# A change to a kernel

A Trainium2 kernel in raw Bass. Each change is traced through the code before it is run; then its result is given, and at the end why.

## The inputs

From the reference program:

~~~python
kernel_name = 'mk_adj_preln_d2_adj_r2_4ad4a1'
~~~

The reference program's inputs, by name, type and shape:

~~~text
x: float32 [16, 512, 384]
adj: float32 [16, 512, 512]
L0_gnn_Wl: float32 [2, 384, 384]
L0_gnn_bl: float32 [2, 384]
L0_gnn_Ws: float32 [2, 384, 384]
L0_gnn_bs: float32 [2, 384]
L0_gnn_Wr: float32 [2, 384, 384]
L0_gnn_br: float32 [2, 384]
L0_gnn_ln_w: float32 [2, 384]
L0_gnn_ln_b: float32 [2, 384]
L1_gnn_W_left: float32 [2, 384, 384]
L1_gnn_W_right: float32 [2, 384, 384]
L1_gnn_W_lin: float32 [2, 384, 384]
L1_gnn_b_lin: float32 [2, 384]
L1_gnn_ln_a: float32 [2, 384]
L1_gnn_ln_b: float32 [2, 384]
~~~

## The kernel

This version passes the check below. Parts that the changes do not touch are left out, as marked.

~~~python
from contextlib import ExitStack
import concourse.bass as bass
from concourse import mybir
ALU = mybir.AluOpType
ACT = mybir.ActivationFunctionType
AX_X = mybir.AxisListType.X
F32 = mybir.dt.float32
F32R = mybir.dt.float32r
P = 128
LAYERS = 4
NORM_EPS, ATT_EPS, SOFT_EPS, EXP_EPS = 1e-5, 1e-10, 1e-12, 1e-3
MIN_COLS = 256
def sections(last):
    out = []
    for l in range(LAYERS):
        ahead = l == LAYERS - 1
        out += [("E", 0, l)] + [("N", 1, 1), ("Z", 1, 1)] * (l == 2) + [("F", 0, l)] + [("X", 1, 0)] * (l == 0)
        out += [("H", 0, l)] + [("Z", 1, 0)] * (l == 0) + [("D", 0, l), ("T", 1, l), ("K", 0, l)] + [("R", 0, l)] * (l % 2)
        out += [("E", 1, l), ("F", 1, l)] + [("X", 0, 0), ("Z", 0, 0)] * (ahead and not last) + [("N", 0, 1)] * (l == 1) + [("H", 1, l)] + [("Z", 0, 1)] * (l == 1) + [("D", 1, l)]
        out += [("T", 0, (l + 1) % LAYERS)] * (not (ahead and last)) + [("K", 1, l)] + [("R", 1, l)] * (l % 2)
    return out
AHEAD = [("X", 0, 0), ("Z", 0, 0), ("T", 0, 0)]
SOFT, EXPL, BOTH = (0, 1), (2, 3), (0, 1, 2, 3)
BESIDE = {(0, 0): (1, 0), (1, 1): (0, 1), (1, LAYERS - 1): (0, 0)}
class Signal:
    def __init__(self, ctx, nc, name, keys, step=1, ahead=0):
        self.sem = ctx.enter_context(nc.semaphore(name))
        self.index = {k: n for n, k in enumerate(keys)}
        assert len(self.index) == len(keys)
        self.turn, self.step, self.ahead = len(keys), step, ahead
    def credit(self, eng):
        if self.turn > self.ahead:
            eng.sem_inc(self.sem, (self.turn - self.ahead) * self.step)
    def at(self, it, key, back=0):
        return (it + 1) * (self.turn * self.step) + (self.index[key] + 1 - back) * self.step
def program(nc, x, adj, adj_t, wl, bl, ws, bs, wr, br, ln_w, ln_b, w_left, w_right, w_lin, b_lin, ln_a, ln_b2, norm_t, out):
    G, S, D = x.shape
    NT, NC, PAIRS = S // P, D // P, G // 2
    DX = D + 2
    SCALE = float(D) ** -0.5
    LOOP, LAST = sections(False), sections(True)
    HALVES = [slice(0, NT // 2), slice(NT // 2, NT)]
    AFTER = 4
    DIAG = NT
    def keys(section, layers, n, loop=LOOP):
        return [(b, l, i) for s, b, l in loop if s == section and l in layers for i in range(n)]
    def jobs_of(s, b, l):
        soft = l in SOFT
        if s == "T":
            return [("T", b, l, c) for c in range(NC)]
        if s == "E" and soft:
            return [("U", b, l, t) for t in range(NT)]
        if s == "E":
            return [("M", b, l, i) for i in range(2 * NC)]
        if s == "F" and soft:
            return [("V", b, l, i) for i in range(2 * NT)]
        if s == "F":
            return [("V", b, l, 0)] + [(k, b, l, t) for t in range(NT) for k in ("UL", "UR")]
        if s == "H" and soft:
            return [("HS", b, l, t) for t in range(NT)]
        if s == "H":
            return [("V", b, l, t) for t in range(1, NT)]
        if s == "D":
            return [("D", b, l, i) for i in range(NT + 1) if soft]
        if s == "K":
            return [("C", b, l, t) for t in range(NT)]
        return []
    jobs = [j for s in LOOP for j in jobs_of(*s)]
    bank_of = {j: n % 8 for n, j in enumerate(jobs)}
    def occupants(order):
        held, before = {}, {}
        for turn in (0, 1):
            for j in [j for s in (LOOP if turn == 0 else order) for j in jobs_of(*s)]:
                before[j] = held.get(bank_of[j])
                held[bank_of[j]] = (j, turn)
        return {j: (k[0], 1 - k[1]) for j, k in before.items() if k}
    V_KEYS = [(b, l, i) for k, b, l, i in jobs if k == "V"]
    with ExitStack() as ctx:
        def sb(name, shape, dt=F32):
            return ctx.enter_context(nc.sbuf_tensor(name, shape, dt))
        def signal(name, k, step=1, ahead=0):
            return Signal(ctx, nc, name, k, step, ahead)
        bank = [ctx.enter_context(nc.psum_tensor(f"bank{i}", [P, 512], F32)) for i in range(8)]
        xs = [sb(f"x{b}", [P, NT, D]) for b in range(2)]
        adjs = [sb(f"adj{b}", [P, NT, S]) for b in range(2)]
        adjt = [sb(f"adjT{b}", [P, NT, S]) for b in range(2)]
        hthi = [sb(f"hThi{b}", [P, NC, S], F32R) for b in range(2)]
        htlo = [sb(f"hTlo{b}", [P, NC, S], F32R) for b in range(2)]
        HRING = 2
# ... lines 90 to 103 left out
        RING = 2
# ... lines 105 to 117 left out
        diag_scratch = sb("diag_scratch", [P, P])
        mv = sb("mv", [P, 2, LAYERS, NT, 2])
        vecs = {k: sb(k, [P, 2, LAYERS, NT]) for k in
                ("rmax", "nmax", "esum", "dsum", "diag", "den", "rec", "rec2", "va", "vb", "root", "rs", "off")}
        xmv = sb("xmv", [P, 2, 2, NT, 2])
        xvec = {k: sb("x" + k, [P, 2, 2, NT]) for k in ("va", "root", "off")}
        x_in = [[signal(f"x_in{b}_{h}", ["x"], 16, 1) for h in range(2)] for b in range(2)]
        adj_in = [signal(f"adj_in{b}", ["a"], 16, 1) for b in range(2)]
        adjt_in = [signal(f"adjT_in{b}", ["a"], 16, 1) for b in range(2)]
        w_in = [signal(f"w_in{s}", [1, 2, 3, 0], 16, 1) for s in range(3)]
        bias_in = [signal(f"bias_in{s}", [1, 2, 3, 0] if s == 2 else [1, 0], 16, 1) for s in range(3)]
        gb_in = signal("gb_in", [1, 3], 32)
        gbt_in = ctx.enter_context(nc.semaphore("gbT_in"))
        stored = [signal(f"stored{b}", ["o"], 32) for b in range(2)]
        full = {k: signal("full_" + k, [(b, l, i) for kk, b, l, i in jobs if kk == k], 1, NC * (k == "T"))
                for k in ("T", "U", "M", "V", "HS", "D", "C", "UL", "UR")}
        row1_done = signal("row1_done", keys("E", SOFT, 1))
        masks_done = ctx.enter_context(nc.semaphore("masks_done"))
        mask_step = ctx.enter_context(nc.semaphore("mask_step"))
        const_done = ctx.enter_context(nc.semaphore("const_done"))
        relu_done = signal("relu_done", keys("T", BOTH, NC), 1, NC)
        hthi_done = signal("hThi_done", keys("T", BOTH, NC), 1, NC)
        htlo_done = signal("hTlo_done", keys("T", BOTH, NC), 1, NC)
        max_done = signal("max_done", keys("E", SOFT, NT))
        nmax_done = signal("nmax_done", keys("E", SOFT, NT))
        above_done = signal("above_done", keys("E", SOFT, 2))
        exp_done = signal("exp_done", keys("F", BOTH, NT))
        masked_done = signal("masked_done", keys("F", SOFT, NT))
        diag_done = signal("diag_done", keys("H", SOFT, NT))
        upper_done = signal("upper_done", keys("F", SOFT, NT))
        lower_done = signal("lower_done", keys("H", SOFT, NT))
        den_done = signal("den_done", keys("H", SOFT, 1))
        rec_done = signal("rec_done", keys("H", SOFT, 1))
        rec2_done = signal("rec2_done", keys("H", SOFT, 1))
        biased_done = signal("biased_done", V_KEYS)
        vhi_done = signal("vhi_done", V_KEYS)
        vlo_done = signal("vlo_done", V_KEYS)
        hs_done = signal("hs_done", keys("H", SOFT, NT))
        dhi_done = signal("dhi_done", keys("D", SOFT, NT + 1))
        dlo_done = signal("dlo_done", keys("D", SOFT, NT + 1))
        mhi_done = signal("mhi_done", keys("E", EXPL, 2 * NC))
        mlo_done = signal("mlo_done", keys("E", EXPL, 2 * NC))
        adjr_done = signal("adjR_done", keys("E", (2,), 1))
        adjl_done = signal("adjL_done", keys("E", EXPL, 1))
        adjl2_done = signal("adjL2_done", keys("E", EXPL, 1))
        right_done = signal("right_done", keys("F", EXPL, NT))
        left_done = signal("left_done", keys("F", EXPL, NT))
        scores_done = signal("scores_done", keys("F", EXPL, NT))
        weighted_done = signal("weighted_done", keys("F", EXPL, NT))
        ahi_done = signal("ahi_done", keys("F", EXPL, NT))
        alo_done = signal("alo_done", keys("F", EXPL, NT))
# ... lines 169 to 179 left out
        off_done = signal("off_done", keys("K", BOTH, 1))
        norm_done = signal("norm_done", keys("K", BOTH, NT))
        gain_done = signal("gain_done", keys("R", BOTH, NT))
        affine_done = signal("affine_done", keys("R", BOTH, NT))
        resid_done = signal("resid_done", keys("R", BOTH, NT))
        x_keys = [(b, 0 if s == "X" else 1, t) for s, b, l in LOOP if s in "XN" for t in range(NT)]
        x_one = [(b, 0 if s == "X" else 1) for s, b, l in LOOP if s in "XN"]
        z_one = [(b, ph) for s, b, ph in LOOP if s == "Z"]
        xstats_done = signal("xstats_done", x_keys, 1, NT)
        xaggr_done = signal("xaggr_done", x_keys, 1, NT)
        xva_done = signal("xva_done", x_one, 1, 1)
        xroot_done = signal("xroot_done", x_one, 1, 1)
        xoff_done = signal("xoff_done", z_one, 1, 1)
        xnorm_done = signal("xnorm_done", [(b, ph, t) for b, ph in z_one for t in range(NT)], 1, NT)
        whi_done = [signal(f"whi_done{s}", [1, 2, 3, 0], 1, 1) for s in range(3)]
        wlo_done = [signal(f"wlo_done{s}", [1, 2, 3, 0], 1, 1) for s in range(3)]
        empties = {"T": relu_done, "U": exp_done, "M": mlo_done, "V": biased_done, "HS": hs_done,
                   "D": dlo_done, "UL": left_done, "UR": right_done}
        def w_turn(it, l):
            return it - (l == 0)
        def h_turn(it, b, l):
            return it - ((b, l) == (0, 0))
        def turns(eng, run, own, split_w=None):
            for s in own:
                s.credit(eng)
            for s in AHEAD:
                run(*s, -1, None)
            if split_w:
                for s in range(3):
                    split_w(s, 0, -1)
            with eng.Fori(0, PAIRS - 1) as it:
                for s in LOOP:
                    run(*s, it, False)
            for s in LAST:
                run(*s, PAIRS - 1, True)
        def inlined(b, ph, last):
            return last is not None and (b, ph) in BESIDE.values()
        def beside_of(s, b, l, last):
            return BESIDE.get((b, l)) if s in "FH" and not (last and l == LAYERS - 1) else None
        block = ctx.enter_context(nc.Block())
        @block.sync
        def _(sp):
            w_dram = lambda s, l: ((wl, wr, ws) if l < 2 else (w_left, w_right, w_lin))[s][l % 2].rearrange("(c p) o -> p c o", p=P)
            b_dram = lambda s, l: ((bl, br, bs) if l < 2 else (None, None, b_lin))[s][l % 2:l % 2 + 1, :].partition_broadcast(P)
            def load_w(s, l, it):
                sp.dma_start(wraw[:, s], w_dram(s, l)).then_inc(w_in[s].sem, 16)
            def load_bias(s, l):
                sp.dma_start(bias[:, s, :], b_dram(s, l)).then_inc(bias_in[s].sem, 16)
            def load_x(b, pair, h):
                rows = x[pair * 2 + b].rearrange("(t p) d -> p t d", p=P)
                sp.dma_start(xs[b][:, HALVES[h], :], rows[:, HALVES[h], :]).then_inc(x_in[b][h].sem, 16)
            def load_adj(b, pair):
                sp.dma_start(adjs[b][:, :, :], adj[pair * 2 + b].rearrange("(t p) s -> p t s", p=P)).then_inc(adj_in[b].sem, 16)
            def load_adjt(b, pair):
                sp.dma_start(adjt[b][:, :, :], adj_t[pair * 2 + b].rearrange("(t p) s -> p t s", p=P)).then_inc(adjt_in[b].sem, 16)
# ... lines 235 to 238 left out
            sp.dma_start(gbt[:, :, :, :], norm_t).then_inc(gbt_in, 16)
            load_adj(0, 0)
            for s in range(3):
                load_w(s, 0, -1)
                load_bias(s, 0)
            for h in range(2):
                load_x(1, 0, h)
            load_adj(1, 0)
            load_adjt(0, 0)
            load_adjt(1, 0)
            def run(s, b, l, it, last):
                nxt = (l + 1) % LAYERS
                if s == "E" and b == 0 and l in (0, 2):
                    prev = it - (l == 0)
                    sp.wait_ge(affine_done.sem, affine_done.at(prev, (1, 3 if l == 0 else 1, NT - 1)))
                    g_, b_ = (ln_w, ln_b) if l == 0 else (ln_a, ln_b2)
                    sp.dma_start(gb[:, 0, :], g_[1:2, :].partition_broadcast(P)).then_inc(gb_in.sem, 16)
                    sp.dma_start(gb[:, 1, :], b_[1:2, :].partition_broadcast(P)).then_inc(gb_in.sem, 16)
                if s == "F" and b == 0:
                    for w in range(3):
                        sp.wait_ge(whi_done[w].sem, whi_done[w].at(w_turn(it, l), l))
                        sp.wait_ge(wlo_done[w].sem, wlo_done[w].at(w_turn(it, l), l))
                        load_w(w, nxt, it)
                if s == "H" and b == 1:
                    if l in SOFT:
                        sp.wait_ge(hs_done.sem, hs_done.at(it, (1, l, NT - 1)))
                    else:
                        sp.wait_ge(biased_done.sem, biased_done.at(it, (1, l, NT - 1)))
                    for w in range(3):
                        if w == 2 or nxt in SOFT:
                            load_bias(w, nxt)
                if s == "R" and l == LAYERS - 1:
                    rows = out[it * 2 + b].rearrange("(t p) d -> p t d", p=P)
                    for h, tiles in enumerate(HALVES):
                        sp.wait_ge(resid_done.sem, resid_done.at(it, (b, l, tiles.stop - 1)))
                        sp.dma_start(rows[:, tiles, :], n[:, tiles, :]).then_inc(stored[b].sem, 16)
                        if not last:
                            load_x(b, it + 1, h)
                    if not last:
                        load_adj(b, it + 1)
                        load_adjt(b, it + 1)
            with sp.Fori(0, PAIRS - 1) as it:
                for s in LOOP:
                    run(*s, it, False)
            for s in LAST:
                run(*s, PAIRS - 1, True)
            for b in range(2):
                sp.wait_ge(stored[b].sem, stored[b].at(PAIRS - 1, "o"))
        @block.tensor
        def _(pe):
            before = {False: occupants(LOOP), True: occupants(LAST)}
            def open_bank(job, it, last):
                if last is not None:
                    (k, b, l, i), turn = before[last][job]
                    s = empties[k] if k != "C" else ctx_done if l in SOFT else ectx_done
                    if not (k == "M" and job[0] in ("UL", "UR")):
                        pe.wait_ge(s.sem, s.at(it - turn, (b, l, i)))
                return bank[bank_of[job]]
            def split_product(dst, terms, ready=None):
                total = 3 * len(terms)
                k = 0
                for n, (shi, slo, rhi, rlo) in enumerate(terms):
                    if ready:
                        ready(n)
                    for a, c in ((shi, rhi), (shi, rlo), (slo, rhi)):
                        ins = pe.matmul(dst, a, c, start=(k == 0), stop=(k == total - 1))
                        k += 1
                return ins
            def wait_h(b, l, it):
                pe.wait_ge(hthi_done.sem, hthi_done.at(h_turn(it, b, l), (b, l, NC - 1)))
                pe.wait_ge(htlo_done.sem, htlo_done.at(h_turn(it, b, l), (b, l, NC - 1)))
            def wait_w(s, l, it):
                pe.wait_ge(whi_done[s].sem, whi_done[s].at(w_turn(it, l), l))
                pe.wait_ge(wlo_done[s].sem, wlo_done[s].at(w_turn(it, l), l))
            def rows_times_w(job, b, t, s, it, last):
                dst = open_bank(job, it, last)
                cols = slice(t * P, (t + 1) * P)
                split_product(dst[:, 0:D], [(hthi[b][:, c, cols], htlo[b][:, c, cols], whi[:, s, c, :], wlo[:, s, c, :])
                                            for c in range(NC)]).then_inc(full[job[0]].sem, 1)
            def complete_scores(b, l, it):
                pe.wait_ge(above_done.sem, above_done.at(it, (b, l, 1)))
                for t in range(1, NT):
                    dst = bank[bank_of[("U", b, l, t)]]
                    for j in range(min(t, NT - 2)):
                        ins = pe.transpose(dst[:, j * P:(j + 1) * P], (upper, lower)[j][:, t - 1 - j, :], ident[:, :])
                    ins.then_inc(full["U"].sem, 1)
            def run(s, b, l, it, last):
                soft = l in SOFT
                for job in jobs_of(s, b, l):
                    kind, _, _, i = job
                    if kind == "T":
                        if l in (0, 2):
                            pe.wait_ge(xnorm_done.sem, xnorm_done.at(it, (b, l // 2, NT - 1)))
                        else:
                            pe.wait_ge(norm_done.sem, norm_done.at(it, (b, l - 1, NT - 1)))
                        dst = open_bank(job, it, last)
                        for t in range(NT):
                            ins = pe.transpose(dst[:, t * P:(t + 1) * P], n[:, t, i * P:(i + 1) * P], ident[:, :])
                        ins.then_inc(full["T"].sem, 1)
                    if kind == "U":
                        if i == 0:
# ... lines 340 to 345 left out
                        if i == 0:
                            ins.then_inc(full["U"].sem, 1)
                        if i == 1:
                            ins.then_inc(row1_done.sem, 1)
                    if kind == "M":
                        side, oc = divmod(i, NC)
# ... lines 352 to 357 left out
                        split_product(dst[:, :], [(whi[:, side, c, cols], wlo[:, side, c, cols], hthi[b][:, c, :], htlo[b][:, c, :])
                                                  for c in range(NC)]).then_inc(full["M"].sem, 1)
                    if kind == "V":
                        side, t = divmod(i, NT) if soft else (2, i)
# ... lines 362 to 370 left out
                    if kind in ("UL", "UR"):
                        side = int(kind == "UR")
                        if i == 0:
                            pe.wait_ge(mhi_done.sem, mhi_done.at(it, (b, l, (side + 1) * NC - 1)))
                            pe.wait_ge(mlo_done.sem, mlo_done.at(it, (b, l, (side + 1) * NC - 1)))
                        cols = slice(i * P, (i + 1) * P)
                        to = slice(0, max((i + 1) * P, MIN_COLS)) if side == 0 else slice(min(i * P, S - MIN_COLS), S)
                        dst = open_bank(job, it, last)
                        split_product(dst[:, to], [(mhi[:, side * NC + c, cols], mlo[:, side * NC + c, cols],
                                                    hthi[b][:, c, to], htlo[b][:, c, to])
                                                   for c in range(NC)]).then_inc(full[kind].sem, 1)
                    if kind == "D":
                        if i == 0:
                            pe.wait_ge(masked_done.sem, masked_done.at(it, (b, l, NT - 1)))
                            pe.wait_ge(upper_done.sem, upper_done.at(it, (b, l, NT - 1)))
                        if i == DIAG:
                            pe.wait_ge(lower_done.sem, lower_done.at(it, (b, l, NT - 1)))
                        dst = open_bank(job, it, last)
                        for t in range(NT):
                            src = lower[:, t, :] if i == DIAG else upper[:, t, :] if t == i else e[:, t, i * P:(i + 1) * P]
                            ins = pe.transpose(dst[:, t * P:(t + 1) * P], src, ident[:, :])
                        ins.then_inc(full["D"].sem, 1)
                    if kind == "C" and soft:
                        cols = slice(i * P, (i + 1) * P)
                        dst = open_bank(job, it, last)
                        pairs = [(j, j) for j in range(i, NT)] + [(DIAG, NT + i)] + [(j, NT + j) for j in range(i)]
                        def parts_ready(k):
                            a = pairs[k][0]
                            pe.wait_ge(dhi_done.sem, dhi_done.at(it, (b, l, a)))
                            pe.wait_ge(dlo_done.sem, dlo_done.at(it, (b, l, a)))
                            if k == 0:
                                pe.wait_ge(vhi_done.sem, vhi_done.at(it, (b, l, 2 * NT - 1)))
                                pe.wait_ge(vlo_done.sem, vlo_done.at(it, (b, l, 2 * NT - 1)))
                        split_product(dst[:, 0:D], [(athi[:, a, cols], atlo[:, a, cols], vhi[:, v, :], vlo[:, v, :])
                                                    for a, v in pairs], parts_ready if i == 0 else None).then_inc(full["C"].sem, 1)
                    if kind == "C" and not soft:
                        cols = slice(i * P, (i + 1) * P)
                        dst = open_bank(job, it, last)
                        def rows_ready(j):
                            pe.wait_ge(ahi_done.sem, ahi_done.at(it, (b, l, j)))
                            pe.wait_ge(alo_done.sem, alo_done.at(it, (b, l, j)))
                            pe.wait_ge(vhi_done.sem, vhi_done.at(it, (b, l, j)))
                            pe.wait_ge(vlo_done.sem, vlo_done.at(it, (b, l, j)))
                        split_product(dst[:, 0:DX], [(athi[:, j, cols], atlo[:, j, cols], linhi[:, j, :], linlo[:, j, :])
                                                     for j in range(NT)], rows_ready if i == 0 else None).then_inc(full["C"].sem, 1)
            pe.wait_ge(masks_done, 3)
            pe.wait_ge(const_done, 3)
            turns(pe, run, [*full.values(), row1_done])
        def source_of(kind, b, l, i):
            return bank[bank_of[(kind, b, l, i)]]
        @block.scalar
        def _(act):
            def split_w(s, l, it):
                act.wait_ge(w_in[s].sem, w_in[s].at(it, l))
                act.activation(whi[:, s], wraw[:, s], ACT.Copy).then_inc(whi_done[s].sem, 1)
            def value_hi(b, l, i, it):
                dst = vhi[:, i, :] if l in SOFT else linhi[:, i, 0:D]
                act.wait_ge(biased_done.sem, biased_done.at(it, (b, l, i)))
                act.activation(dst, biased[:, biased_done.index[(b, l, i)] % RING, :], ACT.Copy).then_inc(vhi_done.sem, 1)
            def softmax_exp(b, l, t, it):
                act.wait_ge(nmax_done.sem, nmax_done.at(it, (b, l, t)))
                act.activation(e[:, t, :], source_of("U", b, l, t)[:, :], ACT.Exp, bias=vecs["nmax"][:, b, l, t:t + 1],
                               scale=SCALE, accum_out=vecs["esum"][:, b, l, t:t + 1]).then_inc(exp_done.sem, 1)
            def att_hi(b, l, t, it):
                act.wait_ge(weighted_done.sem, weighted_done.at(it, (b, l, t)))
                act.activation(athi[:, t, :], e[:, t, :], ACT.Copy).then_inc(ahi_done.sem, 1)
            def run(s, b, l, it, last):
                soft = l in SOFT
                if s == "Z":
                    ph = l
                    act.wait_ge(xoff_done.sem, xoff_done.at(it, (b, ph)))
                    if ph == 0:
                        if last is not None and b == 1:
                            act.wait_ge(relu_done.sem, relu_done.at(it - 1, (0, 0, NC - 1)))
                        if last is not None:
                            act.wait_ge(stored[b].sem, stored[b].at(it - b, "o"))
                    for t in range(NT):
                        act.activation(n[:, t, :], xs[b][:, t, :], ACT.Identity, bias=xvec["off"][:, b, ph, t:t + 1],
                                       scale=xvec["root"][:, b, ph, t:t + 1]).then_inc(xnorm_done.sem, 1)
                if s == "T":
                    for c in range(NC):
                        act.wait_ge(full["T"].sem, full["T"].at(it, (b, l, c)))
                        act.wait_ge(hthi_done.sem, hthi_done.at(it, (b, l, c), HRING))
                        act.wait_ge(htlo_done.sem, htlo_done.at(it, (b, l, c), HRING))
                        if l % 2:
                            g = l // 2
                            act.activation(htf[:, relu_done.index[(b, l, c)] % HRING, :], source_of("T", b, l, c)[:, :], ACT.Relu, bias=gbt[:, g, 1, c:c + 1],
                                           scale=gbt[:, g, 0, c:c + 1]).then_inc(relu_done.sem, 1)
                        else:
                            act.activation(htf[:, relu_done.index[(b, l, c)] % HRING, :], source_of("T", b, l, c)[:, :], ACT.Relu).then_inc(relu_done.sem, 1)
                if s == "E" and not soft:
                    for i in range(2 * NC):
                        act.wait_ge(full["M"].sem, full["M"].at(it, (b, l, i)))
                        act.activation(mhi[:, i, :], source_of("M", b, l, i)[:, :], ACT.Copy).then_inc(mhi_done.sem, 1)
                if s == "E" and soft:
                    act.wait_ge(diag_done.sem, diag_done.at(it, (b, l, 0), 1))
                    act.wait_ge(alo_done.sem, alo_done.at(it - 1, (1, 3, NT - 1)))
                    act.wait_ge(full["U"].sem, full["U"].at(it, (b, l, 0)))
                    act.activation(upper[:, 0:NT - 1, :], source_of("U", b, l, 0)[:, P:S].rearrange("p (j q) -> p j q", q=P),
                                   ACT.Copy).then_inc(above_done.sem, 1)
                    act.wait_ge(row1_done.sem, row1_done.at(it, (b, l, 0)))
                    act.activation(lower[:, 0:NT - 2, :], source_of("U", b, l, 1)[:, 2 * P:S].rearrange("p (j q) -> p j q", q=P),
                                   ACT.Copy).then_inc(above_done.sem, 1)
                    softmax_exp(b, l, 0, it)
                if s == "F" and soft:
                    for i in range(AFTER):
                        value_hi(b, l, i, it)
                    for t in range(1, NT):
                        softmax_exp(b, l, t, it)
                    for i in range(AFTER, 2 * NT):
                        value_hi(b, l, i, it)
                if s == "F" and not soft:
                    value_hi(b, l, 0, it)
                    for t in range(NT):
                        act.wait_ge(scores_done.sem, scores_done.at(it, (b, l, t)))
                        act.activation(e[:, t, :], e[:, t, :], ACT.Exp, scale=SCALE).then_inc(exp_done.sem, 1)
                        if t > 0:
                            att_hi(b, l, t - 1, it)
                if s == "H" and not soft:
                    value_hi(b, l, 1, it)
                    att_hi(b, l, NT - 1, it)
                    for t in range(2, NT):
                        value_hi(b, l, t, it)
                if s == "D" and soft:
                    for i in range(NT + 1):
                        act.wait_ge(full["D"].sem, full["D"].at(it, (b, l, i)))
                        act.activation(athi[:, i, :], source_of("D", b, l, i)[:, :], ACT.Copy).then_inc(dhi_done.sem, 1)
                if s == "K":
                    if b == 1:
                        k, i = ("HS", NT - 1) if soft else ("V", NT - 1)
                        act.wait_ge(full[k].sem, full[k].at(it, (b, l, i)))
                        for w in range(3):
                            split_w(w, (l + 1) % LAYERS, it)
                    if last and (b, l) == (1, 3):
                        act.wait_ge(stored[0].sem, stored[0].at(it, "o"))
                    if not soft:
                        for t in range(NT):
                            act.wait_ge(rrec_done.sem, rrec_done.at(it, (b, l, t)))
                            act.activation(n[:, t, :], source_of("C", b, l, t)[:, 0:D], ACT.Copy,
                                           scale=vecs["rec"][:, b, l, t:t + 1]).then_inc(ectx_done.sem, 1)
                    act.wait_ge(off_done.sem, off_done.at(it, (b, l, 0)))
                    for t in range(NT):
                        act.activation(n[:, t, :], n[:, t, :], ACT.Identity, bias=vecs["off"][:, b, l, t:t + 1],
                                       scale=vecs["rs"][:, b, l, t:t + 1]).then_inc(norm_done.sem, 1)
            act.wait_ge(gbt_in, 16)
            turns(act, run, [relu_done, above_done, exp_done, vhi_done, dhi_done, mhi_done, ahi_done, ectx_done, norm_done, xnorm_done, *whi_done], split_w)
        @block.vector
        def _(dve):
            def add_bias(b, l, i, it):
                slot = i // NT if l in SOFT else 2
                dve.wait_ge(full["V"].sem, full["V"].at(it, (b, l, i)))
                if i % NT == 0:
                    dve.wait_ge(bias_in[slot].sem, bias_in[slot].at(w_turn(it, l), l))
                dve.wait_ge(vhi_done.sem, vhi_done.at(it, (b, l, i), RING))
                dve.wait_ge(vlo_done.sem, vlo_done.at(it, (b, l, i), RING))
                dve.tensor_tensor(biased[:, biased_done.index[(b, l, i)] % RING, :], source_of("V", b, l, i)[:, 0:D],
                                  bias[:, slot, :], ALU.add).then_inc(biased_done.sem, 1)
            def att_lo(b, l, t, it):
                dve.wait_ge(ahi_done.sem, ahi_done.at(it, (b, l, t)))
                dve.tensor_tensor(atlo[:, t, :], e[:, t, :], athi[:, t, :].bitcast(F32), ALU.subtract).then_inc(alo_done.sem, 1)
            def weigh(b, l, t, it):
                dve.wait_ge(exp_done.sem, exp_done.at(it, (b, l, t)))
                dve.tensor_tensor(e[:, t, :], e[:, t, :], adjt[b][:, t, :], ALU.mult).then_inc(weighted_done.sem, 1)
            def stats_x(b, ph, t, it):
                if ph == 0 and t % (NT // 2) == 0:
                    h = t // (NT // 2)
                    dve.wait_ge(x_in[b][h].sem, x_in[b][h].at(it - b, "x"))
                if ph == 1:
                    dve.wait_ge(resid_done.sem, resid_done.at(it, (b, 1, t)))
                dve.bn_stats(stats[:, t, :], xs[b][:, t, :]).then_inc(xstats_done.sem, 1)
            def aggregate_x(b, ph, it):
                dve.wait_ge(xstats_done.sem, xstats_done.at(it, (b, ph, NT - 1)))
                dve.tensor_copy(carrier[:, :], stats[:, NT - 1, 0:1])
                for t in range(NT):
                    dve.bn_aggr(xmv[:, b, ph, t, :], stats[:, t, :]).then_inc(xaggr_done.sem, 1)
                dve.wait_ge(xaggr_done.sem, xaggr_done.at(it, (b, ph, NT - 1)))
                dve.tensor_scalar(xvec["va"][:, b, ph, :], xmv[:, b, ph, :, 1], NORM_EPS, None, ALU.add).then_inc(xva_done.sem, 1)
            def row_max(b, l, t, it):
                dve.wait_ge(full["U"].sem, full["U"].at(it, (b, l, t)))
                dve.tensor_reduce(vecs["rmax"][:, b, l, t:t + 1], source_of("U", b, l, t)[:, :], AX_X, ALU.max).then_inc(max_done.sem, 1)
                dve.wait_ge(max_done.sem, max_done.at(it, (b, l, t)))
                dve.tensor_scalar(vecs["nmax"][:, b, l, t:t + 1], vecs["rmax"][:, b, l, t:t + 1], -SCALE, None,
                                  ALU.mult).then_inc(nmax_done.sem, 1)
            def diagonal_parts(b, l, it):
                dve.wait_ge(masked_done.sem, masked_done.at(it, (b, l, NT - 1)))
                for t in range(NT):
                    dve.wait_ge(diag_done.sem, diag_done.at(it, (b, l, t), 1))
                    dve.tensor_tensor_reduce(diag_scratch[:, :], e[:, t, t * P:(t + 1) * P], ident[:, :], 1.0, 0.0,
                                             ALU.mult, ALU.add, vecs["diag"][:, b, l, t:t + 1]).then_inc(diag_done.sem, 1)
                    dve.tensor_tensor(lower[:, t, :], e[:, t, t * P:(t + 1) * P], m_lo[:, :], ALU.mult).then_inc(lower_done.sem, 1)
            def offset_x(b, ph, it):
                dve.wait_ge(xroot_done.sem, xroot_done.at(it, (b, ph)))
                dve.scalar_tensor_tensor(out=xvec["off"][:, b, ph, :], in0=xmv[:, b, ph, :, 0], scalar=-1.0,
                                         in1=xvec["root"][:, b, ph, :], op0=ALU.mult, op1=ALU.mult).then_inc(xoff_done.sem, 1)
            def run(s, b, l, it, last):
# ... lines 566 to 574 left out
                if s == "T":
                    for c in range(NC):
                        dve.wait_ge(relu_done.sem, relu_done.at(it, (b, l, c)))
                        dve.tensor_copy(hthi[b][:, c, :], htf[:, relu_done.index[(b, l, c)] % HRING, :]).then_inc(hthi_done.sem, 1)
                if s == "E" and soft:
                    dve.wait_ge(above_done.sem, above_done.at(it, (b, l, 0)))
                    row_max(b, l, 0, it)
                if s == "E" and not soft:
                    for i in range(2 * NC):
                        dve.wait_ge(mhi_done.sem, mhi_done.at(it, (b, l, i)))
                        dve.tensor_tensor(mlo[:, i, :], source_of("M", b, l, i)[:, :], mhi[:, i, :].bitcast(F32),
                                          ALU.subtract).then_inc(mlo_done.sem, 1)
# ... lines 587 to 603 left out
                if s == "F" and not soft:
# ... lines 605 to 608 left out
                    for t in range(NT):
                        lo = t * P
                        dve.wait_ge(full["UL"].sem, full["UL"].at(it, (b, l, t)))
                        if t == 0:
                            dve.wait_ge(ahi_done.sem, ahi_done.at(it, (b, l, 0), 1))
                        if t > 0:
                            dve.tensor_tensor(e[:, t, 0:lo], source_of("UL", b, l, t)[:, 0:lo], adjt[b][:, t, 0:lo], ALU.mult)
                        dve.tensor_tensor(lower[:, t, :], source_of("UL", b, l, t)[:, lo:lo + P], upper[:, t, :],
                                          ALU.mult).then_inc(left_done.sem, 1)
                        dve.wait_ge(full["UR"].sem, full["UR"].at(it, (b, l, t)))
                        dve.tensor_tensor(e[:, t, lo:S], source_of("UR", b, l, t)[:, lo:S], adjs[b][:, t, lo:S],
                                          ALU.mult).then_inc(right_done.sem, 1)
# ... lines 621 to 629 left out
                if s == "H" and soft:
                    dve.wait_ge(bias_in[2].sem, bias_in[2].at(w_turn(it, l), l))
                    for t in range(NT):
                        dve.wait_ge(full["HS"].sem, full["HS"].at(it, (b, l, t)))
                        dve.tensor_tensor(hs[:, t, :], source_of("HS", b, l, t)[:, 0:D], bias[:, 2, :], ALU.add).then_inc(hs_done.sem, 1)
                        if t == 1:
# ... lines 636 to 654 left out
                        dve.tensor_tensor(atlo[:, i, :], source_of("D", b, l, i)[:, :], athi[:, i, :].bitcast(F32),
                                          ALU.subtract).then_inc(dlo_done.sem, 1)
                if s == "K":
                    if soft:
                        dve.wait_ge(hs_done.sem, hs_done.at(it, (b, l, NT - 1)))
                        dve.wait_ge(diag_done.sem, diag_done.at(it, (b, l, NT - 1)))
                    for t in range(NT):
                        dve.wait_ge(full["C"].sem, full["C"].at(it, (b, l, t)))
                        if soft:
                            dve.scalar_tensor_tensor(out=n[:, t, :], in0=hs[:, t, :], scalar=v["diag"][:, t:t + 1],
# ... lines 665 to 716 left out
        def _(pool):
            def split_w(s, l, it):
                pool.wait_ge(whi_done[s].sem, whi_done[s].at(it, l))
                pool.tensor_tensor(wlo[:, s], wraw[:, s], whi[:, s].bitcast(F32), ALU.subtract).then_inc(wlo_done[s].sem, 1)
            def value_lo(b, l, i, it):
                hi, dst = (vhi[:, i, :], vlo[:, i, :]) if l in SOFT else (linhi[:, i, 0:D], linlo[:, i, 0:D])
                pool.wait_ge(vhi_done.sem, vhi_done.at(it, (b, l, i)))
                pool.tensor_tensor(dst, biased[:, biased_done.index[(b, l, i)] % RING, :], hi.bitcast(F32),
                                   ALU.subtract).then_inc(vlo_done.sem, 1)
            def root_x(b, ph, it):
                pool.wait_ge(xva_done.sem, xva_done.at(it, (b, ph)))
                pool.tensor_tensor(xvec["root"][:, b, ph, :], xvec["va"][:, b, ph, :], half[:, 1, :],
                                   ALU.pow).then_inc(xroot_done.sem, 1)
            def diagonal(a):
                v = a[:, :, :].rearrange("p t s -> p (t s)")
                return [v[:, t * (S + P):t * (S + P) + P] for t in range(NT)]
            def run(s, b, l, it, last):
                soft = l in SOFT
                beside = beside_of(s, b, l, last)
                if s == "T":
                    for c in range(NC):
                        pool.wait_ge(hthi_done.sem, hthi_done.at(it, (b, l, c)))
                        pool.tensor_tensor(htlo[b][:, c, :], htf[:, relu_done.index[(b, l, c)] % HRING, :], hthi[b][:, c, :].bitcast(F32),
                                           ALU.subtract).then_inc(htlo_done.sem, 1)
                if s == "F" and soft:
                    for i in range(2 * NT):
# ... lines 743 to 749 left out
                if s == "E" and not soft:
# ... lines 751 to 757 left out
                    if l == 2 and b == 0:
                        pool.wait_ge(full["D"].sem, full["D"].at(it, (1, 1, NT)))
                    for t, blk in enumerate(diagonal(adjt[b])):
                        ins = pool.tensor_tensor(upper[:, t, :], blk, m_up[:, :], ALU.mult)
# ... lines 762 to 807 left out
_NAMES = ["L0_gnn_Wl", "L0_gnn_bl", "L0_gnn_Ws", "L0_gnn_bs", "L0_gnn_Wr", "L0_gnn_br", "L0_gnn_ln_w", "L0_gnn_ln_b",
          "L1_gnn_W_left", "L1_gnn_W_right", "L1_gnn_W_lin", "L1_gnn_b_lin", "L1_gnn_ln_a", "L1_gnn_ln_b"]
def kernel(**inputs):
# ... lines 811 to 816 left out
    def give(name, a):
        a = _np.ascontiguousarray(a)
        arrays[f"in_{name}_dram"] = a
        args.append(nc.dram_tensor(f"in_{name}_dram", a.shape, _mybir.dt.from_np(a.dtype), kind="ExternalInput").ap())
# ... lines 821 to 830 left out
    out = nc.dram_tensor("out_0_dram", x.shape, _mybir.dt.float32, kind="ExternalOutput").ap()
# ... lines 832 to 835 left out
~~~

## The check

Each version is built for the chip and then run in the instruction-level simulator with its race detector on. The run must end, and the outputs must be finite and agree with the reference within bounds. A version can fail by a data race, a semaphore race, a deadlock, NaN or inf, wrong values, a read of memory that it has not written, or a refusal by the build. The simulator fills memory that was never written with NaN and refuses most reads of bytes that still belong to an earlier tile. The race detector takes semaphore waits and drains, with what follows from them, as order. Queue order serves between TensorE's matmuls and transposes, except in the row-tile case below; on another engine it does not order a compute instruction's write after an earlier compute instruction's read, whatever the distance. It also counts as data races, when nothing orders them, two engines on one PSUM bank and 32-partition quadrant, reads included; two matmuls from different row tiles of one tiling mode into one bank and quadrant; and two Pool instructions in which different Q7 cores both read or both write the same 16 partitions, the cores being counted from each operand's start partition. A wait on an engine's compute instruction covers its earlier compute instructions. Most reads of SBUF or PSUM bytes last written under another tensor's name are refused, padding included.

## Change 1, to the kernel above

~~~diff
--- before.py
+++ after.py
@@ -8,19 +8,23 @@
 F32R = mybir.dt.float32r
 P = 128
 LAYERS = 4
+SOFT, EXPL, BOTH = (0, 1), (2, 3), (0, 1, 2, 3)
 NORM_EPS, ATT_EPS, SOFT_EPS, EXP_EPS = 1e-5, 1e-10, 1e-12, 1e-3
 MIN_COLS = 256
 def sections(last):
     out = []
     for l in range(LAYERS):
-        ahead = l == LAYERS - 1
-        out += [("E", 0, l)] + [("N", 1, 1), ("Z", 1, 1)] * (l == 2) + [("F", 0, l)] + [("X", 1, 0)] * (l == 0)
-        out += [("H", 0, l)] + [("Z", 1, 0)] * (l == 0) + [("D", 0, l), ("T", 1, l), ("K", 0, l)] + [("R", 0, l)] * (l % 2)
-        out += [("E", 1, l), ("F", 1, l)] + [("X", 0, 0), ("Z", 0, 0)] * (ahead and not last) + [("N", 0, 1)] * (l == 1) + [("H", 1, l)] + [("Z", 0, 1)] * (l == 1) + [("D", 1, l)]
-        out += [("T", 0, (l + 1) % LAYERS)] * (not (ahead and last)) + [("K", 1, l)] + [("R", 1, l)] * (l % 2)
+        nxt, none_next = (l + 1) % LAYERS, last and l == LAYERS - 1
+        ends = [[("L", b, l)] + [("R", b, l)] * (l % 2) for b in range(2)]
+        out += [("E", 0, l)] * (l in EXPL) + [("N", 1, 1), ("Z", 1, 1)] * (l == 2)
+        out += [("F", 0, l)] + [("X", 1, 0)] * (l == 0) + [("H", 0, l)] + [("Z", 1, 0)] * (l == 0)
+        out += [("D", 0, l), ("T", 1, l), ("K", 0, l)]
+        out += [("E", 1, l)] + ends[0] if l in SOFT else ends[0] + [("E", 1, l)]
+        out += [("F", 1, l)] + [("X", 0, 0), ("Z", 0, 0)] * (l == LAYERS - 1 and not last) + [("N", 0, 1)] * (l == 1)
+        out += [("H", 1, l)] + [("Z", 0, 1)] * (l == 1) + [("D", 1, l)]
+        out += [("T", 0, nxt)] * (not none_next) + [("K", 1, l)] + [("E", 0, nxt)] * (nxt in SOFT and not none_next) + ends[1]
     return out
-AHEAD = [("X", 0, 0), ("Z", 0, 0), ("T", 0, 0)]
-SOFT, EXPL, BOTH = (0, 1), (2, 3), (0, 1, 2, 3)
+AHEAD = [("X", 0, 0), ("Z", 0, 0), ("T", 0, 0), ("E", 0, 0)]
 BESIDE = {(0, 0): (1, 0), (1, 1): (0, 1), (1, LAYERS - 1): (0, 0)}
 class Signal:
     def __init__(self, ctx, nc, name, keys, step=1, ahead=0):
@@ -40,7 +44,7 @@
     SCALE = float(D) ** -0.5
     LOOP, LAST = sections(False), sections(True)
     HALVES = [slice(0, NT // 2), slice(NT // 2, NT)]
-    AFTER = 4
+    AFTER = 3
     DIAG = NT
     def keys(section, layers, n, loop=LOOP):
         return [(b, l, i) for s, b, l in loop if s == section and l in layers for i in range(n)]
@@ -66,7 +70,8 @@
             return [("C", b, l, t) for t in range(NT)]
         return []
     jobs = [j for s in LOOP for j in jobs_of(*s)]
-    bank_of = {j: n % 8 for n, j in enumerate(jobs)}
+    skip = jobs.index(("M", 0, 2, 2 * NC - 1))
+    bank_of = {j: (n + (n >= skip) * (-len(jobs) % 8)) % 8 for n, j in enumerate(jobs)}
     def occupants(order):
         held, before = {}, {}
         for turn in (0, 1):
@@ -74,6 +79,7 @@
                 before[j] = held.get(bank_of[j])
                 held[bank_of[j]] = (j, turn)
         return {j: (k[0], 1 - k[1]) for j, k in before.items() if k}
+    ROW_KEYS = [(b, l, t) for s, b, l in LOOP if l in SOFT and s in "EF" for t in ([0] if s == "E" else range(1, NT))]
     V_KEYS = [(b, l, i) for k, b, l, i in jobs if k == "V"]
     with ExitStack() as ctx:
         def sb(name, shape, dt=F32):
@@ -129,18 +135,19 @@
         gb_in = signal("gb_in", [1, 3], 32)
         gbt_in = ctx.enter_context(nc.semaphore("gbT_in"))
         stored = [signal(f"stored{b}", ["o"], 32) for b in range(2)]
-        full = {k: signal("full_" + k, [(b, l, i) for kk, b, l, i in jobs if kk == k], 1, NC * (k == "T"))
+        full = {k: signal("full_" + k, ROW_KEYS if k == "U" else [(b, l, i) for kk, b, l, i in jobs if kk == k], 1,
+                          {"T": NC, "U": 1}.get(k, 0))
                 for k in ("T", "U", "M", "V", "HS", "D", "C", "UL", "UR")}
-        row1_done = signal("row1_done", keys("E", SOFT, 1))
+        row1_done = signal("row1_done", keys("E", SOFT, 1), 1, 1)
         masks_done = ctx.enter_context(nc.semaphore("masks_done"))
         mask_step = ctx.enter_context(nc.semaphore("mask_step"))
         const_done = ctx.enter_context(nc.semaphore("const_done"))
         relu_done = signal("relu_done", keys("T", BOTH, NC), 1, NC)
         hthi_done = signal("hThi_done", keys("T", BOTH, NC), 1, NC)
         htlo_done = signal("hTlo_done", keys("T", BOTH, NC), 1, NC)
-        max_done = signal("max_done", keys("E", SOFT, NT))
-        nmax_done = signal("nmax_done", keys("E", SOFT, NT))
-        above_done = signal("above_done", keys("E", SOFT, 2))
+        max_done = signal("max_done", ROW_KEYS, 1, 1)
+        nmax_done = signal("nmax_done", ROW_KEYS, 1, 1)
+        above_done = signal("above_done", keys("E", SOFT, 2), 1, 2)
         exp_done = signal("exp_done", keys("F", BOTH, NT))
         masked_done = signal("masked_done", keys("F", SOFT, NT))
         diag_done = signal("diag_done", keys("H", SOFT, NT))
@@ -197,7 +204,7 @@
                    "D": dlo_done, "UL": left_done, "UR": right_done}
         def w_turn(it, l):
             return it - (l == 0)
-        def h_turn(it, b, l):
+        def e_turn(it, b, l):
             return it - ((b, l) == (0, 0))
         def turns(eng, run, own, split_w=None):
             for s in own:
@@ -248,7 +255,7 @@
             load_adjt(1, 0)
             def run(s, b, l, it, last):
                 nxt = (l + 1) % LAYERS
-                if s == "E" and b == 0 and l in (0, 2):
+                if s == "F" and b == 0 and l in (0, 2):
                     prev = it - (l == 0)
                     sp.wait_ge(affine_done.sem, affine_done.at(prev, (1, 3 if l == 0 else 1, NT - 1)))
                     g_, b_ = (ln_w, ln_b) if l == 0 else (ln_a, ln_b2)
@@ -305,8 +312,8 @@
                         k += 1
                 return ins
             def wait_h(b, l, it):
-                pe.wait_ge(hthi_done.sem, hthi_done.at(h_turn(it, b, l), (b, l, NC - 1)))
-                pe.wait_ge(htlo_done.sem, htlo_done.at(h_turn(it, b, l), (b, l, NC - 1)))
+                pe.wait_ge(hthi_done.sem, hthi_done.at(it, (b, l, NC - 1)))
+                pe.wait_ge(htlo_done.sem, htlo_done.at(it, (b, l, NC - 1)))
             def wait_w(s, l, it):
                 pe.wait_ge(whi_done[s].sem, whi_done[s].at(w_turn(it, l), l))
                 pe.wait_ge(wlo_done[s].sem, wlo_done[s].at(w_turn(it, l), l))
@@ -316,7 +323,7 @@
                 split_product(dst[:, 0:D], [(hthi[b][:, c, cols], htlo[b][:, c, cols], whi[:, s, c, :], wlo[:, s, c, :])
                                             for c in range(NC)]).then_inc(full[job[0]].sem, 1)
             def complete_scores(b, l, it):
-                pe.wait_ge(above_done.sem, above_done.at(it, (b, l, 1)))
+                pe.wait_ge(above_done.sem, above_done.at(e_turn(it, b, l), (b, l, 1)))
                 for t in range(1, NT):
                     dst = bank[bank_of[("U", b, l, t)]]
                     for j in range(min(t, NT - 2)):
@@ -428,7 +435,7 @@
                 act.wait_ge(biased_done.sem, biased_done.at(it, (b, l, i)))
                 act.activation(dst, biased[:, biased_done.index[(b, l, i)] % RING, :], ACT.Copy).then_inc(vhi_done.sem, 1)
             def softmax_exp(b, l, t, it):
-                act.wait_ge(nmax_done.sem, nmax_done.at(it, (b, l, t)))
+                act.wait_ge(nmax_done.sem, nmax_done.at(e_turn(it, b, l) if t == 0 else it, (b, l, t)))
                 act.activation(e[:, t, :], source_of("U", b, l, t)[:, :], ACT.Exp, bias=vecs["nmax"][:, b, l, t:t + 1],
                                scale=SCALE, accum_out=vecs["esum"][:, b, l, t:t + 1]).then_inc(exp_done.sem, 1)
             def att_hi(b, l, t, it):
@@ -463,16 +470,16 @@
                         act.wait_ge(full["M"].sem, full["M"].at(it, (b, l, i)))
                         act.activation(mhi[:, i, :], source_of("M", b, l, i)[:, :], ACT.Copy).then_inc(mhi_done.sem, 1)
                 if s == "E" and soft:
-                    act.wait_ge(diag_done.sem, diag_done.at(it, (b, l, 0), 1))
-                    act.wait_ge(alo_done.sem, alo_done.at(it - 1, (1, 3, NT - 1)))
+                    act.wait_ge(alo_done.sem, alo_done.at(it if (b, l) == (0, 0) else it - 1, (1, 3, NT - 1)))
                     act.wait_ge(full["U"].sem, full["U"].at(it, (b, l, 0)))
                     act.activation(upper[:, 0:NT - 1, :], source_of("U", b, l, 0)[:, P:S].rearrange("p (j q) -> p j q", q=P),
                                    ACT.Copy).then_inc(above_done.sem, 1)
                     act.wait_ge(row1_done.sem, row1_done.at(it, (b, l, 0)))
                     act.activation(lower[:, 0:NT - 2, :], source_of("U", b, l, 1)[:, 2 * P:S].rearrange("p (j q) -> p j q", q=P),
                                    ACT.Copy).then_inc(above_done.sem, 1)
+                if s == "F" and soft:
+                    act.wait_ge(diag_done.sem, diag_done.at(it, (b, l, 0), 1))
                     softmax_exp(b, l, 0, it)
-                if s == "F" and soft:
                     for i in range(AFTER):
                         value_hi(b, l, i, it)
                     for t in range(1, NT):
@@ -508,6 +515,7 @@
                             act.wait_ge(rrec_done.sem, rrec_done.at(it, (b, l, t)))
                             act.activation(n[:, t, :], source_of("C", b, l, t)[:, 0:D], ACT.Copy,
                                            scale=vecs["rec"][:, b, l, t:t + 1]).then_inc(ectx_done.sem, 1)
+                if s == "L":
                     act.wait_ge(off_done.sem, off_done.at(it, (b, l, 0)))
                     for t in range(NT):
                         act.activation(n[:, t, :], n[:, t, :], ACT.Identity, bias=vecs["off"][:, b, l, t:t + 1],
~~~

### Trace

1. The diff, in order.
- `SOFT, EXPL, BOTH` moves above `sections`. `sections` now puts soft `("E", 0, nxt)` at the end of a layer after `("K", 1, l)`, splits a new section `L` off from `K`, and for soft layers puts `L`/`R` of b=0 after `("E", 1, l)`. `AHEAD` gains `("E", 0, 0)`.
- `AFTER` goes from 4 to 3.
- `bank_of` gets a shift of `-len(jobs) % 8` from job `("M", 0, 2, 2 * NC - 1)` on.
- `ROW_KEYS` replaces the key order of `full["U"]`, `max_done` and `nmax_done` (ahead 1). `row1_done` gets ahead 1, `above_done` ahead 2.
- `h_turn` becomes `e_turn`; `wait_h` uses `it`; `complete_scores` and `softmax_exp` (t=0) use `e_turn`.
- Sync: the `gb` load hangs on `F` instead of `E`.
- Scalar: the `diag_done` wait and `softmax_exp(0)` move from E to F; the `alo_done` turn changes for (0,0); the norm moves to `L`.

2. Semaphore counts with the ahead section. `row1_done` keys follow LOOP: (1,0), (0,1), (1,1), (0,0), so turn = 4. The credit is 4-1 = 3. AHEAD at it=-1 increments to 4, and `at(-1, (0,0,0))` = 0+4 = 4. In iteration 0, (1,0) gives 5 and `at(0, (1,0,0))` = 4+1 = 5. `above_done` has 8 keys, credit 6, and AHEAD brings it to 8 = `at(-1, (0,0,1))`. `ROW_KEYS` has 16 entries with NT=4 and (0,0,0) last; credit 15 becomes 16 in AHEAD. F(0,0) then adds rows 1..3 as 17..19, matching `at(0, (0,0,1))` = 17. LAST omits E(0,0), and nothing there waits for it. These counts agree.

3. Does `wait_h` with plain `it` match? T(0,0) and E(0,0) now carry the same `it`, both in AHEAD at -1 and at the end of an iteration, and the `hthi_done` keys have (0,0) last. Its call sites fall in omitted lines, so only the definition can be checked. For a call in E it is right.

4. Are `upper` and `lower` free without the `diag_done` wait in E? Their soft readers are the transposes of `complete_scores` and of D, all on TensorE, issued before the next U. `full["U"]` waited on by Scalar covers those. DVE's `lower` writes are ordered through `lower_done`, which PE awaited for the DIAG job. After layer 3, `alo_done.at(it, (1,3,NT-1))` covers E(0,0); in AHEAD it is 0+turn, which the credit meets. `e` is first written in F behind `diag_done` and `full["U"]`. This closes.

5. Section L on Scalar. `norm_done` increments still come (0,l) then (1,l), the K key order. E(1,l) on Scalar needs U(1,l), which needs T(1,l), issued earlier; no printed wait makes U need L(0,l). No cycle appears here.

6. Banks with the skip. Suppose D=256, so NC=2. A soft (b,l) has 2+4+8+4+5+4 = 27 jobs and an explicit one 2+4+1+8+3+4 = 22, so the total is 196 and the shift is 4, for 200 positions. For (0,2), with M0 on bank p: M1 on p+1, M2 on p+2, M3 on p+7, V0 on p, UL0 on p+1, UR0 on p+2. The exemption `if not (k == "M" and job[0] in ("UL","UR"))` leaves UL0 to its `mlo_done` wait for M1, which covers bank p+1; UR0 waits for M3, which covers p+2. UL3 on p+7 comes later still. This closes.

7. AHEAD: `open_bank` does not wait when `last is None`. The tail of LOOP is T(0,0) two jobs, C(1,3) four, U(0,0) four. U2 and U3 take the banks of T0 and T1. Relu reads those on Scalar, but `wait_h` needs `hthi_done`, which follows `relu_done`. This is ordered provided the call is in U.

8. Banks at the iteration start. LOOP now begins with `("F", 0, 0)`, so V0..V7 of (0,0) are n = 0..7, on banks 0..7. The last four jobs, U(0,0,0..3), sit at positions 196..199, banks 4..7 (any total is padded to a multiple of 8, so this does not hang on NC). C(1,3,0..3) hold banks 0..3. Which wait protects U0 in bank 4 from V4?

9. `occupants` places U(0,0,0) at the end of turn 0, and in turn 1 V4 finds `(U(0,0,0), 0)`, returned with `1 - k[1]` = 1. `open_bank` then waits `s.at(it - turn, (b, l, i))` with `s = empties["U"]` = `exp_done`, hence `exp_done.at(it - 1, (0,0,0))`. But `exp_done` is declared `keys("F", BOTH, NT)` without ahead, and its (0,0) keys come first: the Exp that empties U issued in iteration it-1 runs in F(0,0) of iteration it and counts to `at(it, ...)`. At it=0 the wait is 0+1 = 1 and the credit is the whole turn, so it passes at once. At a middle trip it=5 it asks for 5*turn+1, met by the F of iteration 4. In the last trip it is one turn stale as well. T does not have this trouble, because its own emptying key (`relu_done`) is last in its turn.

10. Does another wait close it? `complete_scores` waits `above_done` of E, whose two Scalar copies precede Exp of row 0 on the queue. Scalar issues that Exp only in F, after `diag_done`, `nmax_done`. Where PE calls `complete_scores`, and the V preamble, lie in omitted lines, but the printed `wait_w` covers only weights. The ring waits bind DVE, not PE. So V4 may write bank 4 while `softmax_exp(0)` reads it. V5..V7 likewise write banks 5..7, which DVE's `row_max` and Scalar's Exp read for rows 1..3; their waits on `exp_done.at(it-1, ...)` are just as stale.

11. The consequences are matmul writes to banks read by ScalarE and VectorE with no order between them. The Trainium skill says two engines on one PSUM bank and quadrant at once is a collision that hardware does not arbitrate, and that semaphores must guard by bank. Overwritten scores would also give wrong values.

12. Remaining places. The `gb` load under `F` keeps its `affine_done` wait. `AFTER` = 3 leaves V3 on bank 7 in the (0,0) case, where U3 lives, or on a bank free of its own U rows elsewhere. By step 8 the banks are V0..V3 on 0..3, so V3 is on bank 3 even for (0,0); the bank-7 remark is wrong and V4 is the first conflict.

13. Forecast: the stale turn on `exp_done` for U(0,0) is met in the first F(0,0) of iteration 0, before any output exists. The race detector should report V4..V7 against the Exp or row-max reads of banks 4..7. Wrong values would come only behind it, and no deadlock was found. The remaining doubt is a wait in the omitted V lines.

Verdict before the run: it fails with a data race (chance of passing: 8 in 100).

### Result

The version failed with a data race.

~~~text
PsumBankConflict: PSUM bank conflict (core 0): PE WRITE(bank4) and the earlier Activation READ(bank4) both use PSUM bank 4, partitions 0-31, and nothing orders them: the earlier instruction is Activation instruction #13 and engine PE is only synchronized with Activation instructions through #11.
Prior Instruction I-5224 : ACT Activation wait:S[nmax_done]>=R[Activation_tmp_5221] out=[dt.float32@e_set:[[2048, 128], [1, 512]], dt.float32@esum_set:[[32, 128], [1, 1]]] in=[dt.float32@bank4_set:[[512, 128], [1, 512]], dt.float32@nmax_set:[[32, 128], [1, 1]], 0.05103103630798288, 0] func=ActivationFunctionType.Exp  update:S[exp_done]++1
Current Instruction I-446 :  PE Matmult wait:S[exp_done]>=R[PE_tmp_443] out=[dt.float32@bank4_set:[[512, 128], [1, 384]]] in=[dt.float32r@whi_set+1152:[[3456, 128], [1, 384]], dt.float32r@hThi0_set:[[1536, 128], [1, 128]]] start_tensor_calc=True stop_tensor_calc=False tile_size=(128, 128) tile_position=(0, 0) 
~~~

## Trying a fix

Steps 8 to 10 found it: the PE Matmult into bank4 is V4, its `exp_done` wait one turn stale for the Activation Exp. `it` must replace `it - 1`. Also, 384 columns mean NC = 3: the skip puts UL0 on M3's bank, uncovered by its wait for M2; lift that exemption.

~~~diff
--- before.py
+++ after.py
@@ -299,5 +299,6 @@
                     (k, b, l, i), turn = before[last][job]
                     s = empties[k] if k != "C" else ctx_done if l in SOFT else ectx_done
-                    if not (k == "M" and job[0] in ("UL", "UR")):
+                    turn -= int((k, b, l) == ("U", 0, 0))
+                    if not (k == "M" and (job[0] == "UR" or job[0] == "UL" and job[3] > 0)):
                         pe.wait_ge(s.sem, s.at(it - turn, (b, l, i)))
                 return bank[bank_of[job]]
~~~

V4 to V7 of (0,0) now wait for the Exp of the same trip, which follows the row maximum through `nmax_done`. UL0 waits for M3's `mlo_done`, produced in E before F. The new risk is a deadlock if `complete_scores` comes after V5 in the left-out lines, but other soft sections already put V4 to V7 on their U banks. A fault in unprinted lines remains possible; passing is likelier. Chance of passing: 82 in 100.

The patched version passed the check.

The run confirms the same-trip turn for V4 to V7 and that no deadlock follows, which the try had left to unprinted lines; the patched version was not run on a chip. The patch cures the reported fault: V4 to V7 give up running ahead of the Exps of their rows. The UL0 hunk is supported by the bank count, but it was not run alone, so the need for it is not proven.

## Why change 1 failed

The checker's rule decides: two engines on one PSUM bank and quadrant need an order, reads included. The Trainium skill's PSUM page agrees: the chip does not arbitrate, so colliding reads can return wrong data, and scores may be overwritten. Before the change, E(0,0) and the Exp that empties its banks shared an iteration, so the turn that `occupants` returned was right.

The trace in hindsight. Step 9 decided it, with step 8's banks.

Step 6 is false: "Suppose D=256, so NC=2" should be D=384, NC=3, with 28 jobs per soft and 25 per explicit (b,l), 212 in all. For (0,2), M5 then takes p+1, V0 p+2, UL0 p+3, the bank of M3. UL0 skipped the bank wait and its own wait reaches M2, so "This closes" does not follow: a second fault likely stood there, unless a left-out line orders it. The patched version makes UL0 wait for M3; no run tested the old exemption alone.

Step 7's "U2 and U3 take the banks of T0 and T1" is, with NC = 3, U1..U3 on those of T0..T2. Step 8's positions 196..199 are likewise 212..215; its banks 4..7 hold. Step 12 corrects its own bank-7 remark. Steps 3, 7 and 10 leaned on left-out lines; the message settles step 10's doubt for V4.

To carry over. When a producer section moves to the end of a loop body and its consumer stays in the next iteration, recompute the turn of every wait that frees the producer's PSUM banks, and take the shapes from one consistent set before closing bank counts.
